# A change to a kernel

A Trainium2 kernel in Tile for eight cores. Each change is traced through the code before it is run; then its result is given, and at the end why.

## The inputs

From the reference program:

~~~python
kernel_name = 'mk_audio_tower_d1_tok_audfeat768_r4_2f3e78'
~~~

The reference program's inputs, by name, type and shape, before any split over the cores:

~~~text
x: bfloat16 [4, 750, 192]
L0_tok_gamma: bfloat16 [192]
L0_tok_beta: bfloat16 [192]
L0_tok_w: bfloat16 [192]
L0_tok_b: bfloat16 [1]
L0_attn_Wq: bfloat16 [192, 192]
L0_attn_Wk: bfloat16 [192, 192]
L0_attn_Wv: bfloat16 [192, 192]
L0_attn_Wproj: bfloat16 [192, 192]
L0_ffn_Wg: bfloat16 [192, 8]
L0_ffn_W1: bfloat16 [8, 192, 768]
L0_ffn_b1: bfloat16 [8, 768]
L0_ffn_W2: bfloat16 [8, 768, 192]
L0_ffn_b2: bfloat16 [8, 192]
~~~

## The kernel

This version passes the check below.

~~~python
import contextlib
import numpy as np
import ml_dtypes
import concourse.bass as bass
import concourse.tile as tile
from concourse import mybir
F32 = mybir.dt.float32
BF = mybir.dt.bfloat16
F16 = mybir.dt.float16
U32 = mybir.dt.uint32
OP = mybir.AluOpType
ACTF = mybir.ActivationFunctionType
NB, N, D, KEEP = 4, 750, 192, 525
PT, NCH = 125, 6
NH, HD = 12, 16
C = 528
Q = 264
E, DF, NM = 8, 768, 6
DG = D + 16
class Half:
    def __init__(self, name, j0, n, T, chunks):
        self.name, self.j0, self.n, self.T, self.TP, self.chunks = name, j0, n, T, n // T, chunks
HA = Half("A", 0, 128, 1, (0, 1))
HB = Half("B", 128, 136, 2, (2, 3, 4))
def input_shard_spec():
    return {"x": (("core_a", "core_b"), None, None)}
def _consts():
    bf = ml_dtypes.bfloat16
    fold = np.zeros((128, 128), np.float32)
    for k in range(128):
        for m in range(128):
            if k // 32 == m // 32 and k % 16 == m % 16:
                fold[k, m] = 1
    i2 = np.concatenate([np.eye(64), np.eye(64)], 0).astype(np.float32)
    perm = np.zeros((192, 384), np.float32)
    for h in range(NH):
        base = (h // 4) * 128 + (h % 4) * 32
        for d in range(HD):
            perm[h * 16 + d, base + d] = 1
            if d % 2 == 0:
                perm[h * 16 + d + 1, base + 16 + d] = -1
            else:
                perm[h * 16 + d - 1, base + 16 + d] = 1
    permk = np.zeros((128, 768), np.float32)
    permk[:96, :384] = perm[:96]
    permk[:96, 384:] = perm[96:]
    io8 = np.tile(np.arange(8, dtype=np.float32)[None], (128, 1))
    cb = np.concatenate([permk, fold, i2, io8], 1).astype(bf)
    tab = np.zeros((8, 128, 592), np.float16)
    cs = np.zeros((8, 128, C), np.float32)
    freq = 1.0 / 10000.0 ** (np.arange(8, dtype=np.float32) / 8)
    for pid in range(8):
        h = pid % 2
        pos = np.arange(C) ^ h
        tab[pid, :, :C] = pos
        tab[pid, :, C:] = pos[:128, None] <= (2 * np.arange(64) + h)[None, :]
        ang = pos[None, :].astype(np.float32) * freq[:, None].astype(np.float32)
        for s in range(4):
            for d in range(16):
                cs[pid, 32 * s + d] = np.cos(ang[d // 2])
                cs[pid, 32 * s + 16 + d] = np.sin(ang[d // 2])
    return cb, tab, cs
def weave(*plan):
    for gen, k in plan:
        i = 0
        while k is None or i < k:
            if next(gen, "end") == "end":
                break
            i += 1
def run(gen):
    for _ in gen:
        pass
def kernel(tc, ins, outs):
    nc = tc.nc
    out = outs[0]
    cb_np, tab_np, cs_np = _consts()
    d_cb = nc.inline_tensor(cb_np, name="cst_bf")
    d_tab = nc.inline_tensor(tab_np, name="cst_tab")
    d_cs = nc.inline_tensor(cs_np, name="cst_cs")
    MM = nc.tensor.matmul
    st = contextlib.ExitStack()
    with st:
        con = st.enter_context(tc.sbuf_pool(name="con", bufs=1))
        wk = st.enter_context(tc.sbuf_pool(name="wk", bufs=1))
        ps = st.enter_context(tc.psum_pool(name="ps", bufs=1))
        def sbank(p, name):
            return ps.tile([p, 512], F32, name=name, tag="s", bufs=4)
        def bank(p, name, tag):
            return ps.tile([p, 512], F32, name=name, tag=tag, bufs=1)
        everyA = con.tile([HA.TP, 8, D], BF, name="everyA")
        everyB = con.tile([HB.TP, 2, 8, D], BF, name="everyB")
        xg = con.tile([PT, NCH, DG], BF, name="xg")
        x = xg[:, :, 0:D]
        xsrc = ins["x"][0].rearrange("(c p) d -> p c d", p=PT)
        nc.sync.dma_start(out=x[:, 0:3, :], in_=xsrc[:, 0:3, :])
        nc.scalar.dma_start(out=x[:, 3:6, :], in_=xsrc[:, 3:6, :])
        gcol = con.tile([96, 2, 2], BF, name="gcol")
        nc.sync.dma_start(out=gcol[:, 0, :], in_=ins["L0_tok_gamma"][:].rearrange("(k p) -> p k", p=96))
        nc.sync.dma_start(out=gcol[:, 1, :], in_=ins["L0_tok_w"][:].rearrange("(k p) -> p k", p=96))
        wgn = con.tile([96, 2, 8], BF, name="wgn")
        nc.sync.dma_start(out=wgn[:], in_=ins["L0_ffn_Wg"][:, :].rearrange("(k p) e -> p k e", p=96))
        pid = nc.sync.partition_id()
        cb = con.tile([128, cb_np.shape[1]], BF, name="cb")
        wqkv = {}
        for nm in ("Wk", "Wq", "Wv", "Wproj"):
            wqkv[nm] = con.tile([96, 2, D], BF, name=nm)
        def wload(nm):
            nc.sync.dma_start(out=wqkv[nm][:], in_=ins["L0_attn_" + nm][:, :].rearrange("(k p) d -> p k d", p=96))
        wload("Wk")
        nc.sync.dma_start(out=cb[:], in_=d_cb[:, :])
        tab = con.tile([128, 592], F16, name="tab")
        nc.sync.dma_start(out=tab[:], in_=d_tab[bass.ds(pid, 1), :, :].rearrange("a p f -> (a p) f"))
        wload("Wq")
        wload("Wv")
        cs = con.tile([128, C], F32, name="cs")
        nc.sync.dma_start(out=cs[:], in_=d_cs[bass.ds(pid, 1), :, :].rearrange("a p f -> (a p) f"))
        wload("Wproj")
        b2s = con.tile([8, D], BF, name="b2s")
        nc.sync.dma_start(out=b2s[:], in_=ins["L0_ffn_b2"][:, :])
        w1a = con.tile([128, E, DF], BF, name="w1a")
        w1b = con.tile([128, E, DF], BF, name="w1b")
        w2 = con.tile([128, E, NM, D], BF, name="w2")
        for g in range(4):
            es = slice(2 * g, 2 * g + 2)
            nc.sync.dma_start(out=w1a[:, es, :], in_=ins["L0_ffn_W1"][es, 0:128, :].rearrange("e p f -> p e f"))
            nc.sync.dma_start(out=w1b[0:64, es, :], in_=ins["L0_ffn_W1"][es, 128:192, :].rearrange("e p f -> p e f"))
            for e in (2 * g, 2 * g + 1):
                nc.sync.dma_start(out=w2[:, e, :, :], in_=ins["L0_ffn_W2"][e].rearrange("(m p) d -> p m d", p=128))
        perm = cb[:96, 0:768].rearrange("p (k f) -> p k f", k=2)
        fold = cb[:, 768:896]
        i2 = cb[:, 896:960]
        iota8 = cb[:, 960:968]
        iota = tab[:PT, 0:C]
        mask = tab[:, C:C + 64]
        ident = con.tile([128, 128], BF, name="ident")
        nc.gpsimd.memset(ident[:], 0.0)
        nc.gpsimd.affine_select(out=ident[:], in_=ident[:], pattern=[[1, 128]], compare_op=OP.not_equal,
                                fill=1.0, base=0, channel_multiplier=-1)
        warm = con.tile([1, 8], F32, name="warm")
        nc.vector.memset(warm[:], 0.0)
        nc.scalar.activation(out=warm[:], in_=warm[:], func=ACTF.Erf)
        dummy = con.tile([128, 512], BF, name="dummy")
        nc.vector.memset(dummy[:], 0.0)
        onesb = con.tile([128, 128], BF, name="onesb")
        nc.vector.memset(onesb[:], 1.0)
        mones = con.tile([PT, 1], BF, name="mones")
        nc.vector.memset(mones[:], -1.0)
        nc.vector.memset(w1b[64:128, 0:4, :], 0.0)
        mhalf = con.tile([128, NCH], F32, name="mhalf")
        nc.vector.memset(mhalf[:], -0.5)
        identf = con.tile([PT, PT], F32, name="identf")
        nc.gpsimd.tensor_copy(out=identf[:], in_=ident[:PT, :PT])
        rbase = con.tile([PT, NCH], F32, name="rbase")
        nc.gpsimd.iota(rbase[:], pattern=[[PT, NCH]], base=0, channel_multiplier=1, allow_small_or_imprecise_dtypes=True)
        vx = con.tile([128, 5, NH, 32], BF, name="vx")
        xn2s = {}
        for H in (HA, HB):
            xn2s[H] = con.tile([H.TP, H.T, 256], BF, name="xn2" + H.name)
        front = tc.manual_schedule(engines={mybir.EngineType.PE, mybir.EngineType.Activation, mybir.EngineType.DVE, mybir.EngineType.Pool})
        front.__enter__()
        pw = bank(128, "pwarm", "z")
        def busy(k):
            for _ in range(k):
                MM(pw[:], lhsT=dummy[:, 0:128], rhs=dummy[:], start=True, stop=True)
        busy(5)
        def heat(p, k, w=512):
            for _ in range(k):
                MM(p[:, 0:w], lhsT=dummy[:, 0:p.shape[0]], rhs=dummy[:, 0:w], start=True, stop=True)
        xt = con.tile([96, 2, N], BF, name="xt")
        gw32 = wk.tile([96, 2], F32, name="gw32")
        gwr = wk.tile([96, 2, 2], BF, name="gwr")
        bst = wk.tile([PT, NCH, 6], F32, name="bst")
        mv = wk.tile([PT, NCH, 2], F32, name="mv")
        for hf in range(2):
            p = [sbank(96, "pxt") for _ in range(2)]
            for c in range(3):
                for io in range(2):
                    MM(p[io][:, PT * c:PT * c + PT], lhsT=x[:, 3 * hf + c, 96 * io:96 * io + 96], rhs=ident[:PT, :PT], start=True, stop=True)
            for io in range(2):
                nc.scalar.copy(out=xt[:, io, 375 * hf:375 * hf + 375], in_=p[io][:, 0:375])
            for c in range(3):
                nc.vector.bn_stats(out=bst[:, 3 * hf + c, :], in_=x[:, 3 * hf + c, :])
            if hf == 0:
                nc.vector.tensor_tensor(out=gw32[:], in0=gcol[:, 0, :], in1=gcol[:, 1, :], op=OP.mult)
                nc.vector.tensor_copy(out=gwr[:, :, 0], in_=gw32[:])
                nc.vector.tensor_tensor(out=gwr[:, :, 1], in0=gw32[:], in1=gwr[:, :, 0], op=OP.subtract)
            busy(2)
        for c in range(NCH):
            nc.vector.bn_aggr(out=mv[:, c, :], in_=bst[:, c, :])
        pd = bank(PT, "pd", "m")
        for c in [NCH] + list(range(NCH)):
            for io in range(2):
                l = xt[:, io, PT * c:PT * c + PT] if c < NCH else onesb[:96, 0:PT]
                MM(pd[:, 2 * c:2 * c + 2], lhsT=l, rhs=gwr[:, io, :], start=(io == 0), stop=(io == 1))
        busy(4)
        ve = wk.tile([PT, NCH], F32, name="ve")
        nc.vector.tensor_scalar(out=ve[:], in0=mv[:, :, 1], scalar1=1e-5, scalar2=None, op0=OP.add)
        rv = wk.tile([PT, NCH], F32, name="rv")
        nc.vector.reciprocal(out=rv[:], in_=ve[:])
        dcp = wk.tile([PT, NCH + 1, 2], F32, name="dcp")
        nc.vector.tensor_copy(out=dcp[:].rearrange("p a b -> p (a b)"), in_=pd[:, 0:14])
        ds = wk.tile([PT, NCH + 1], F32, name="ds")
        nc.vector.tensor_tensor(out=ds[:], in0=dcp[:, :, 0], in1=dcp[:, :, 1], op=OP.add)
        nd = wk.tile([PT, NCH], F32, name="nd")
        nc.vector.scalar_tensor_tensor(out=nd[:], in0=mv[:, :, 0], scalar=ds[:, NCH:NCH + 1], in1=ds[:, 0:NCH], op0=OP.mult, op1=OP.subtract)
        dr = wk.tile([PT, NCH], F32, name="dr")
        nc.vector.scalar_tensor_tensor(out=dr[:], in0=nd[:], scalar=-1.0, in1=rv[:], op0=OP.mult, op1=OP.mult)
        ab = wk.tile([PT, NCH], F32, name="ab")
        nc.vector.scalar_tensor_tensor(out=ab[:], in0=nd[:], scalar=-1.0, in1=nd[:], op0=OP.mult, op1=OP.max)
        key = wk.tile([PT, NCH], F32, name="key")
        nc.vector.tensor_tensor(out=key[:], in0=ab[:], in1=dr[:], op=OP.mult)
        nkey = wk.tile([PT, NCH], F32, name="nkey")
        nc.vector.tensor_scalar(out=nkey[:], in0=key[:], scalar1=-1.0, scalar2=None, op0=OP.mult)
        def split(dst, src):
            nc.vector.tensor_copy(out=dst[:, :, 0:8], in_=src)
            nc.vector.tensor_tensor(out=dst[:, :, 8:16], in0=src, in1=dst[:, :, 0:8], op=OP.subtract)
        pg = bank(96, "pg", "Y")
        for k in range(2):
            MM(pg[:, 0:8], lhsT=onesb[:96, 0:96], rhs=wgn[:, k, :], start=(k == 0), stop=(k == 1))
        wgc = wk.tile([96, 2, 8], F32, name="wgc")
        nc.vector.scalar_tensor_tensor(out=wgc[:], in0=pg[:, 0:8].unsqueeze(1).to_broadcast([96, 2, 8]), scalar=-1.0 / D, in1=wgn[:], op0=OP.mult, op1=OP.add)
        wgh = wk.tile([96, 2, 16], BF, name="wgh")
        split(wgh, wgc[:])
        wpt = con.tile([96, 2, DG], BF, name="wpt")
        rstd = wk.tile([PT, NCH], F32, name="rstd")
        nc.gpsimd.tensor_tensor(out=rstd[:], in0=ve[:], in1=mhalf[:PT, :], op=OP.pow)
        nmr = wk.tile([PT, NCH], F32, name="nmr")
        nc.gpsimd.tensor_tensor(out=nmr[:], in0=mv[:, :, 0], in1=rstd[:], op=OP.mult)
        nc.gpsimd.tensor_scalar(out=nmr[:], in0=nmr[:], scalar1=-1.0, scalar2=None, op0=OP.mult)
        nc.gpsimd.memset(vx[:], 1.0)
        kps = [sbank(PT, "kps") for _ in range(2)]
        kv = [k[:].rearrange("p (c b) -> p c b", b=128)[:, :, 0:PT] for k in kps]
        for c in reversed(range(NCH)):
            MM(kv[c // 4][:, c % 4, :], lhsT=key[:, c:c + 1].to_broadcast([PT, PT]), rhs=identf[:], start=True, stop=True)
        sbc = wk.tile([PT, NCH, PT], F32, name="sbc")
        xn = con.tile([PT, NCH, D], BF, name="xn")
        def norm(c):
            nc.scalar.activation(out=xn[:, c, :], in_=x[:, c, :], func=ACTF.Identity, bias=nmr[:, c:c + 1], scale=rstd[:, c:c + 1])
        norm(0)
        nc.scalar.copy(out=sbc[:, 4:6, :], in_=kv[1][:, 0:2, :])
        norm(1)
        nc.scalar.copy(out=sbc[:, 0:4, :], in_=kv[0])
        G = wk.tile([PT, NCH, NCH, PT], BF, name="G")
        U = wk.tile([PT, NCH, PT], BF, name="U")
        acc = wk.tile([PT, NCH], F32, name="acc")
        for c in reversed(range(NCH)):
            nc.vector.tensor_scalar(out=G[:, c, c:NCH, :], in0=sbc[:, c:NCH, :], scalar1=key[:, c:c + 1], scalar2=0.0,
                                    op0=OP.is_gt, op1=OP.add, accum_out=acc[:, c:c + 1])
        for lo in (3, 0):
            for c in range(lo, lo + 3):
                nc.scalar.activation(out=U[:, c, :], in_=sbc[:, c, :], func=ACTF.Sign, bias=nkey[:, c:c + 1])
            nc.scalar.activation(out=U[:, lo:lo + 3, :], in_=U[:, lo:lo + 3, :], func=ACTF.Square)
            nc.gpsimd.affine_select(out=U[:, lo:lo + 3, :], in_=U[:, lo:lo + 3, :], pattern=[[0, 3], [1, PT]], compare_op=OP.is_gt, fill=0.0, base=0, channel_multiplier=-1)
        for c in range(2, NCH):
            norm(c)
        nc.gpsimd.memset(w1b[64:128, 4:8, :], 0.0)
        nc.sync.dma_start(out=w1b[64:65, :, :], in_=ins["L0_ffn_b1"][:, :].unsqueeze(0))
        for H in (HA, HB):
            nc.gpsimd.memset(xn2s[H][:, :, 192:193], 1.0)
            nc.gpsimd.memset(xn2s[H][:, :, 193:256], 0.0)
        def stack_w(nm):
            w = wqkv[nm]
            p = [sbank(96, "pw") for _ in range(2)]
            o = con.tile([96, 2, 384], BF, name="st" + nm)
            for io in range(2):
                for k in range(2):
                    MM(p[io][:, 0:384], lhsT=w[:, k, 96 * io:96 * io + 96], rhs=perm[:, k, :], start=(k == 0), stop=(k == 1))
                nc.scalar.copy(out=o[:, io, :], in_=p[io][:, 0:384])
            return o
        def transpose_w(nm, o, tag):
            p = bank(96, "pt" + nm, tag)
            for io in range(2):
                for k in range(2):
                    MM(p[:, 192 * io + 96 * k:192 * io + 96 * k + 96], lhsT=wqkv[nm][:, k, 96 * io:96 * io + 96], rhs=ident[:96, :96], start=True, stop=True)
            nc.scalar.copy(out=o, in_=p[:, 0:384].rearrange("p (a b) -> p a b", a=2))
        wks = stack_w("Wk")
        wqs = stack_w("Wq")
        wvt = con.tile([96, 2, D], BF, name="wvt")
        transpose_w("Wv", wvt[:], "h")
        transpose_w("Wproj", wpt[:, :, 0:D], "Y")
        pr = bank(PT, "pr", "m")
        for k in range(2):
            for ko in range(2):
                MM(pr[:96, 32 + 16 * k:48 + 16 * k], lhsT=wqkv["Wproj"][:, ko, 96 * k:96 * k + 96], rhs=wgh[:, ko, :], start=(ko == 0), stop=(ko == 1))
        for c in range(NCH):
            for io in range(2):
                MM(pr[:, 128 + 16 * c:144 + 16 * c], lhsT=xt[:, io, PT * c:PT * c + PT], rhs=wgh[:, io, :], start=(io == 0), stop=(io == 1))
        first = True
        for c in reversed(range(NCH)):
            for c2 in range(c + 1, NCH):
                MM(pr[:, c2:c2 + 1], lhsT=G[:, c, c2, :], rhs=mones[:], start=first, stop=False, skip_group_check=True)
                first = False
            if c == 1:
                busy(1)
                for cc_ in (3, 4, 5, 0, 1, 2):
                    MM(pr[:, cc_:cc_ + 1], lhsT=U[:, cc_, :], rhs=mones[:], start=False, stop=False, skip_group_check=True)
            elif c:
                busy(1 if c > 3 else 2 if c == 2 else 1)
        busy(2)
        rb = wk.tile([PT, NCH], F32, name="rb")
        nc.vector.tensor_tensor(out=rb[:], in0=acc[:], in1=rbase[:], op=OP.add)
        rank = wk.tile([PT, NCH], F32, name="rank")
        nc.vector.tensor_tensor(out=rank[:], in0=pr[:, 0:NCH], in1=rb[:], op=OP.add)
        P = con.tile([PT, NCH, C], BF, name="P")
        for lo, hi in ((0, 256), (256, C)):
            for c in range(NCH):
                nc.vector.tensor_scalar(out=P[:, c, lo:hi], in0=iota[:, lo:hi], scalar1=rank[:, c:c + 1], scalar2=None, op0=OP.is_equal)
        front.__exit__(None, None, None)
        xnt = con.tile([96, 2, C], BF, name="xnt")
        kt = con.tile([128, 3, C], BF, name="kt")
        qt = con.tile([128, 3, Q], BF, name="qt")
        def permute(H):
            c0, nc_ = 2 * H.j0, 2 * H.n
            if H is HA:
                p = [sbank(96, "px") for _ in range(2)]
                for c in range(NCH):
                    for io in range(2):
                        MM(p[io][:, 0:nc_], lhsT=xn[:, c, 96 * io:96 * io + 96], rhs=P[:, c, c0:c0 + nc_], start=(c == 0), stop=(c == NCH - 1))
                nc.scalar.copy(out=xnt[:, 0, c0:c0 + nc_], in_=p[0][:, 0:nc_])
                nc.scalar.copy(out=xnt[:, 1, c0:c0 + nc_], in_=p[1][:, 0:nc_])
                heat(bank(128, "heat", "z"), 2)
                return
            p = [bank(96, "px", "m"), bank(96, "px", "h")]
            for io in range(2):
                for c in range(NCH):
                    MM(p[io][:, 0:nc_], lhsT=xn[:, c, 96 * io:96 * io + 96], rhs=P[:, c, c0:c0 + nc_], start=(c == 0), stop=(c == NCH - 1))
                    if c == 2:
                        yield
                nc.scalar.copy(out=xnt[:, io, c0:c0 + nc_], in_=p[io][:, 0:nc_])
                yield
        def qkv(H):
            c0, nc_, n = 2 * H.j0, 2 * H.n, H.n
            p = sbank(128, "pqa") if H is HA else bank(128, "pqa", "z")
            for j in range(3):
                for io in range(2):
                    MM(p[:, n * j:n * j + n], lhsT=wqs[:, io, 128 * j:128 * j + 128], rhs=xnt[:, io, c0:c0 + nc_:2], start=(io == 0), stop=(io == 1))
            qa = wk.tile([128, 3, n], BF, name="qa", tag="qa", bufs=2)
            nc.vector.tensor_tensor(out=qa[:], in0=p[:, 0:3 * n].rearrange("p (a b) -> p a b", a=3),
                                    in1=cs[:, c0:c0 + nc_:2].unsqueeze(1).to_broadcast([128, 3, n]), op=OP.mult)
            yield
            for j in range(3):
                p = bank(128, "pk", "m") if H is HB and j == 0 else sbank(128, "pk")
                for io in range(2):
                    MM(p[:, 0:nc_], lhsT=wks[:, io, 128 * j:128 * j + 128], rhs=xnt[:, io, c0:c0 + nc_], start=(io == 0), stop=(io == 1))
                nc.vector.tensor_tensor(out=kt[:, j, c0:c0 + nc_], in0=p[:, 0:nc_], in1=cs[:, c0:c0 + nc_], op=OP.mult)
            yield
            pf = bank(128, "pq", "z")
            MM(pf[:, 0:3 * n], lhsT=fold, rhs=qa[:].rearrange("p a b -> p (a b)"), start=True, stop=True)
            nc.scalar.copy(out=qt[:, :, H.j0:H.j0 + n], in_=pf[:, 0:3 * n].rearrange("p (a b) -> p a b", a=3))
            yield
            pv = bank(128, "pvv", "Y") if H is HA else sbank(128, "pvv")
            for i, c in enumerate(H.chunks[:2]):
                for io in range(2):
                    MM(pv[:, D * i:D * i + D], lhsT=xnt[:, io, 128 * c:128 * c + 128], rhs=wvt[:, io, :], start=(io == 0), stop=(io == 1))
            for i, c in enumerate(H.chunks[:2]):
                nc.scalar.copy(out=vx[:, c, :, 0:16], in_=pv[:, D * i:D * i + D].rearrange("p (h d) -> p h d", h=NH))
            if len(H.chunks) > 2:
                pv = bank(128, "pv4", "z")
                for io in range(2):
                    MM(pv[0:16, 0:D], lhsT=xnt[:, io, 512:528], rhs=wvt[:, io, :], start=(io == 0), stop=(io == 1))
                nc.scalar.copy(out=vx[0:16, 4, :, 0:16], in_=pv[0:16, 0:D].rearrange("p (h d) -> p h d", h=NH))
            yield
        def router_terms():
            wpg = wk.tile([96, 2, 8], F32, name="wpg")
            nc.vector.reduce_sum(out=wpg[:], in_=pr[:96, 32:64].rearrange("p (k s e) -> p k e s", k=2, s=2), axis=mybir.AxisListType.X)
            split(wpt[:, :, D:DG], wpg[:])
            xwg = wk.tile([PT, NCH, 8], F32, name="xwg")
            nc.vector.reduce_sum(out=xwg[:], in_=pr[:, 128:224].rearrange("p (k s e) -> p k e s", k=NCH, s=2), axis=mybir.AxisListType.X)
            split(xg[:, :, D:DG], xwg[:])
        def behind(inst, first):
            tc.add_manual_dep(inst.ins, first.ins.name, mybir.DependencyInfo(mybir.DependencyClass.NoSync, mybir.DependencyReason.DATA), reason="order")
        def attention(H, S):
            n = H.n
            last = H.chunks[-1]
            todo = [(c, sp) for c in range(last + 1) for sp in range(2)]
            def geo(c):
                q0 = max(H.j0, 64 * c)
                return q0, H.j0 + n - q0, (128 if c < 4 else 16)
            def weights(c, sp):
                q0, m, nk = geo(c)
                p = [sbank(128, "psc") for _ in range(2)]
                for j in range(3):
                    for s in range(2):
                        r = 32 * (2 * sp + s)
                        MM(p[s][:nk, j * m:j * m + m], lhsT=kt[r:r + 32, j, 128 * c:128 * c + nk], rhs=qt[r:r + 32, j, q0:q0 + m], start=True, stop=True)
                w32s = []
                for s in range(2):
                    w32 = wk.tile([128, 3, m], F32, name="w32", tag="w32", bufs=6)
                    nc.scalar.activation(out=w32[:nk].rearrange("p a b -> p (a b)"), in_=p[s][:nk, 0:3 * m], func=ACTF.Erf, scale=0.25)
                    w32s.append(w32)
                return c, w32s
            def finish(c, w32s):
                q0, m, nk = geo(c)
                ws = []
                dg = min(64, m) if 64 * c >= H.j0 else 0
                for w32 in w32s:
                    w = wk.tile([128, 3, m], BF, name="w", tag="w", bufs=12)
                    if m > dg:
                        eng = nc.gpsimd if H is HA else nc.vector
                        i = eng.tensor_scalar(out=w[:nk, :, dg:m], in0=w32[:nk, :, dg:m], scalar1=1.0, scalar2=None, op0=OP.add)
                        if "after" in S and H is HB:
                            behind(i, S["after"])
                    if dg:
                        i = nc.vector.scalar_tensor_tensor(out=w[:nk, :, 0:dg], in0=w32[:nk, :, 0:dg], scalar=1.0,
                                                           in1=mask[:nk, 0:dg].unsqueeze(1).to_broadcast([nk, 3, dg]), op0=OP.add, op1=OP.mult)
                        if "after" in S:
                            behind(i, S["after"])
                    ws.append(w)
                return ws
            def av(c, ws):
                if "Y" not in S:
                    S["Y"] = bank(128, "Y", "Y")
                Y = S["Y"]
                q0, m, nk = geo(c)
                for j in range(3):
                    for sl in range(4):
                        MM(Y[32 * sl:32 * sl + 32, j * n + q0 - H.j0:j * n + n], lhsT=vx[:nk, c, 4 * j + sl, :], rhs=ws[sl][:nk, j, :],
                           start=(c == 0 and j == 0), stop=(c == last), tile_position=(0, 32 * sl), skip_group_check=True)
            held = []
            kept = []
            def score(keep=False):
                if todo:
                    kept.append(weights(*todo.pop(0)))
                    if not keep:
                        late()
            def late():
                while kept:
                    held.append(finish(*kept.pop(0)))
            done = []
            def mix():
                if len(held) >= 2:
                    av(len(done), held.pop(0) + held.pop(0))
                    done.append(1)
            return score, mix, late
        def chain_begin(H, S):
            T, TP = H.T, H.TP
            h = bank(TP, "hps", "h")
            S["h"] = h
            for t in range(T):
                for c in range(NCH):
                    a = 2 * (H.j0 + t)
                    MM(h[:, DG * t:DG * t + DG], lhsT=P[:, c, a:a + 2 * T * (TP - 1) + 1:2 * T], rhs=xg[:, c, :],
                       start=(t == 0 and c == 0), stop=False, skip_group_check=True)
                yield
        def chain(H, S, heats):
            T, TP, n, nm = H.T, H.TP, H.n, H.name
            Y = S["Y"]
            ysb = wk.tile([128, 3, n], BF, name="ysb" + nm)
            nc.scalar.copy(out=ysb[:].rearrange("p a b -> p (a b)"), in_=Y[:, 0:3 * n])
            yield
            pt = [bank(TP, "pty", "m" if t == 0 else "Y") for t in range(T)]
            heat(pt[0], heats[0])
            for t in range(T):
                for j in range(3):
                    MM(pt[t][:, 128 * j:128 * j + 128], lhsT=ysb[:, j, t::T], rhs=ident[:], start=True, stop=True)
            den = wk.tile([TP, T, NH], F32, name="den" + nm)
            pv = [pt[t][:, 0:384].rearrange("p (h x) -> p h x", x=32) for t in range(T)]
            for t in range(T):
                nc.vector.tensor_scalar(out=den[:, t, :], in0=pv[t][:, :, 16], scalar1=1e-6, scalar2=None, op0=OP.max)
            rec = wk.tile([TP, T, NH], F32, name="rec" + nm)
            nc.vector.reciprocal(out=rec[:], in_=den[:])
            yn = wk.tile([TP, T, D], BF, name="yn" + nm)
            for t in range(T):
                nc.vector.tensor_tensor(out=yn[:, t, :].rearrange("p (h d) -> p h d", h=NH), in0=pv[t][:, :, 0:16],
                                        in1=rec[:, t, :].unsqueeze(2).to_broadcast([TP, NH, 16]), op=OP.mult)
            yield
            p = bank(96, "pyt", "z" if H is HA else "m")
            heat(p, heats[1])
            for k in range(2):
                for t in range(T):
                    o = n * k + TP * t
                    MM(p[:, o:o + TP], lhsT=yn[:, t, 96 * k:96 * k + 96], rhs=ident[:TP, :TP], start=True, stop=True)
            yt = wk.tile([96, 2, n], BF, name="yt" + nm)
            nc.scalar.copy(out=yt[:].rearrange("p a b -> p (a b)"), in_=p[:, 0:2 * n])
            yield
            h = S["h"]
            for t in range(T):
                for k in range(2):
                    MM(h[:, DG * t:DG * t + DG], lhsT=yt[:, k, TP * t:TP * t + TP], rhs=wpt[:, k, :], start=False, stop=(k == 1), skip_group_check=True)
            bs = wk.tile([TP, T, 6], F32, name="bs" + nm)
            mv2 = wk.tile([TP, T, 2], F32, name="mv2" + nm)
            for t in range(T):
                nc.vector.bn_stats(out=bs[:, t, :], in_=h[:, DG * t:DG * t + D])
            for t in range(T):
                nc.vector.bn_aggr(out=mv2[:, t, :], in_=bs[:, t, :])
            ve2 = wk.tile([TP, T], F32, name="ve2" + nm)
            nc.vector.tensor_scalar(out=ve2[:], in0=mv2[:, :, 1], scalar1=1e-5, scalar2=None, op0=OP.add)
            rs2 = wk.tile([TP, T], F32, name="rs2" + nm)
            nc.gpsimd.tensor_tensor(out=rs2[:], in0=ve2[:], in1=mhalf[:TP, 0:T], op=OP.pow)
            hv = h[:, 0:DG * T].rearrange("p (t c) -> p t c", t=T)
            lg = wk.tile([TP, T, 8], F32, name="lg" + nm)
            nc.vector.reduce_sum(out=lg[:], in_=hv[:, :, D:DG].rearrange("p t (s e) -> p t e s", s=2), axis=mybir.AxisListType.X)
            hsb = con.tile([TP, T, D], F32, name="hsb" + nm)
            S["hsb"] = hsb
            nc.scalar.copy(out=hsb[:], in_=hv[:, :, 0:D])
            m8 = wk.tile([TP, T, 8], F32, name="m8" + nm)
            ix = wk.tile([TP, T, 8], U32, name="ix" + nm)
            for t in range(T):
                nc.vector.max(out=m8[:, t, :], in_=lg[:, t, :])
            for t in range(T):
                nc.vector.max_index(out=ix[:, t, :], in_max=m8[:, t, :], in_values=lg[:, t, :])
            df = wk.tile([TP, T], F32, name="df" + nm)
            nc.vector.tensor_tensor(out=df[:], in0=m8[:, :, 0], in1=m8[:, :, 1], op=OP.subtract)
            ixf = wk.tile([TP, T, 2], F32, name="ixf" + nm)
            nc.vector.tensor_copy(out=ixf[:], in_=ix[:, :, 0:2])
            eq = wk.tile([TP, T, 2, 8], F32, name="eq" + nm)
            nc.vector.tensor_tensor(out=eq[:], in0=ixf[:].unsqueeze(3).to_broadcast([TP, T, 2, 8]),
                                    in1=iota8[:TP, :].unsqueeze(1).unsqueeze(1).to_broadcast([TP, T, 2, 8]), op=OP.is_equal)
            dz = wk.tile([TP, T], F32, name="dz" + nm)
            idz = nc.vector.tensor_tensor(out=dz[:], in0=df[:], in1=rs2[:], op=OP.mult)
            sg = wk.tile([TP, 2, T], F32, name="sg" + nm)
            nc.scalar.activation(out=sg[:, 0, :], in_=dz[:], func=ACTF.Sigmoid)
            nc.scalar.activation(out=sg[:, 1, :], in_=dz[:], func=ACTF.Sigmoid, scale=-1.0)
            xn2 = xn2s[H]
            for t in range(T):
                ixn = nc.vector.tensor_scalar(out=xn2[:, t, 0:192], in0=hsb[:, t, :], scalar1=mv2[:, t, 0:1], scalar2=rs2[:, t:t + 1], op0=OP.subtract, op1=OP.mult)
                behind(ixn, idz)
            cwa = wk.tile([TP, T, 2, 8], F32, name="cwa" + nm)
            cw = wk.tile([TP, T, 8], BF, name="cw" + nm)
            nc.vector.tensor_tensor(out=cwa[:], in0=eq[:], in1=sg[:].rearrange("p i t -> p t i").unsqueeze(3).to_broadcast([TP, T, 2, 8]), op=OP.mult)
            nc.vector.tensor_tensor(out=cw[:], in0=cwa[:, :, 0, :], in1=cwa[:, :, 1, :], op=OP.add)
            yield
            dg = con.tile([TP, T, E, TP], BF, name="dg" + nm)
            xe = con.tile([128, E, 2, n], BF, name="xe" + nm)
            S["xe"] = xe
            for e0 in range(0, E, 2):
                eng = nc.vector if e0 == 0 else nc.gpsimd
                i = eng.tensor_tensor(out=dg[:, :, e0:e0 + 2, :], in0=cw[:, :, e0:e0 + 2].unsqueeze(3).to_broadcast([TP, T, 2, TP]),
                                  in1=ident[:TP, :TP].unsqueeze(1).unsqueeze(1).to_broadcast([TP, T, 2, TP]), op=OP.mult)
                if e0 == 0:
                    S["dg"] = i
            for e in range(E):
                p = bank(128, "pe", "m") if e % 2 == 0 else sbank(128, "pe") if H is HA else bank(128, "pe", "Y")
                for i in range(2):
                    for t in range(T):
                        o = n * i + TP * t
                        MM(p[:, o:o + TP], lhsT=xn2[:, t, 128 * i:128 * i + 128], rhs=dg[:, t, e, :], start=True, stop=True)
                o = xe[:, e].rearrange("p a b -> p (a b)")
                if e % 2 == 0:
                    nc.scalar.copy(out=o, in_=p[:, 0:2 * n])
                else:
                    nc.vector.tensor_copy(out=o, in_=p[:, 0:2 * n])
                if e == 1:
                    p = bank(8, "pct", "m" if H is HA else "Y")
                    for t in range(T):
                        MM(p[:, TP * t:TP * t + TP], lhsT=cw[:, t, :], rhs=ident[:TP, :TP], start=True, stop=True)
                    cwt = con.tile([8, n], BF, name="cwt" + nm)
                    S["cwt"] = cwt
                    nc.vector.tensor_copy(out=cwt[:], in_=p[:, 0:n])
                if e % 2 == 1:
                    yield
        def moe(H, S):
            T, TP, n, nm = H.T, H.TP, H.n, H.name
            xe, hsb = S["xe"], S["hsb"]
            hT = {}
            def up(e):
                p = [sbank(128, "hp") for _ in range(2)]
                h = wk.tile([128, NM, n], BF, name="hT", tag="hT", bufs=3)
                for m in range(NM):
                    for k in range(2):
                        for c in range(2):
                            w = (w1a if k == 0 else w1b)[:, e, 128 * m + 64 * c:128 * m + 64 * c + 64]
                            r = xe[:, e, k, :]
                            MM(p[m // 3][64 * c:64 * c + 64, n * (m % 3):n * (m % 3) + n], lhsT=w, rhs=r, start=(m % 3 == 0 and k == 0), stop=(k == 1),
                               tile_position=(0, 64 * c), skip_group_check=True)
                    if m % 2 == 1 and m < 5:
                        yield
                nc.scalar.activation(out=h[:, 0:3, :].rearrange("p a b -> p (a b)"), in_=p[0][:, 0:3 * n], func=ACTF.Relu)
                if H is HA and e > 2:
                    nc.scalar.activation(out=h[:, 3:6, :].rearrange("p a b -> p (a b)"), in_=p[1][:, 0:3 * n], func=ACTF.Relu)
                else:
                    nc.vector.tensor_scalar(out=h[:, 3:6, :].rearrange("p a b -> p (a b)"), in0=p[1][:, 0:3 * n], scalar1=0.0, scalar2=None, op0=OP.max)
                hT[e] = h
            def down(e):
                h = hT[e]
                if e == 0:
                    S["z"] = bank(128, "z", "z")
                z = S["z"]
                for g in range(0, NM, 2):
                    for m, d in ((g, 0), (g, 1), (g + 1, 0), (g + 1, 1), (g, 2), (g + 1, 2)):
                        o = 64 * (d if d < 2 else m % 2)
                        zz = z[o:o + 64, 0:n] if d < 2 else z[o:o + 64, n:2 * n]
                        MM(zz, lhsT=w2[:, e, m, 64 * d:64 * d + 64], rhs=h[:, m, :], start=(e == 0 and m == 0 and d < 2), stop=False,
                           tile_position=(0, o), skip_group_check=True)
                    if g < 4:
                        yield
            yield from up(0)
            yield
            for e in range(1, E):
                yield from up(e)
                yield
                yield from down(e - 1)
                yield
            yield from down(E - 1)
            z = S["z"]
            for d in range(3):
                o = 64 * (d % 2)
                zz = z[o:o + 64, 0:n] if d < 2 else z[o:o + 64, n:2 * n]
                MM(zz, lhsT=b2s[:, 64 * d:64 * d + 64], rhs=S["cwt"][:], start=False, stop=True, tile_position=(0, o), skip_group_check=True)
            yield "z"
            zs = wk.tile([128, 2, n], BF, name="zs" + nm)
            nc.scalar.copy(out=zs[:, 0, :], in_=z[:, 0:n])
            nc.vector.tensor_copy(out=zs[:, 1, :], in_=z[:, n:2 * n])
            fin = con.tile([TP, T, D], BF, name="fin" + nm)
            p = bank(TP, "pf", "m")
            for t in range(T):
                MM(p[:, D * t:D * t + 128], lhsT=zs[:, 0, TP * t:TP * t + TP], rhs=ident[:], start=True, stop=True)
                MM(p[:, D * t + 128:D * t + 192], lhsT=zs[:, 1, TP * t:TP * t + TP], rhs=i2, start=True, stop=True)
            nc.vector.tensor_tensor(out=fin[:].rearrange("p a b -> p (a b)"), in0=p[:, 0:D * T], in1=hsb[:].rearrange("p a b -> p (a b)"), op=OP.add)
            S["fin"] = fin
            yield
        with tc.collective(replica_groups=[list(range(8))], shared_outs=[everyA[:], everyB[:]], sems=2) as cc:
            SA, SB = {}, {}
            middle = tc.manual_schedule(engines={mybir.EngineType.PE})
            middle.__enter__()
            run(permute(HA))
            pB, qA, qB = permute(HB), qkv(HA), qkv(HB)
            warmer = []
            def newheat(tag):
                warmer.append(bank(128, "heat", tag))
            def onheat():
                heat(warmer[-1], 1)
            def latew():
                SB["after"] = SA["dg"]
                late()
                del SB["after"]
            def go(*gens):
                for g in gens:
                    if callable(g):
                        g()
                    else:
                        next(g, None)
            PA, VA, _ = attention(HA, SA)
            PB, VB, late = attention(HB, SB)
            cA, cB = chain(HA, SA, (0, 0, 0, 0)), chain(HB, SB, (0, 0, 0, 0))
            mA = moe(HA, SA)
            router_terms()
            hA, hB = chain_begin(HA, SA), chain_begin(HB, SB)
            steps = {"a": cA, "b": cB, "p": pB, "t": qA, "q": qB, "S": PA, "W": VA, "P": PB, "V": VB, "M": mA, "g": hA, "h": hB, "n": lambda: newheat("m"), "N": lambda: newheat("Y"), "K": lambda: PB(True), "w": latew, "d": onheat}
            for one in ("ttpptppStSqSgSWWaqaqNddPPaddPaddPVqhKhnddaVKwMMMVPaPMMMVaPPMMMaVMMM"
                        "bMbMMMbMMMbMMMMMMMMMMMMMMMMbMbMMMbMMMb"):
                with tc.high_priority(200) if one in "abW" else contextlib.nullcontext():
                    go(steps[one])
            run(cA)
            run(cB)
            while next(mA) != "z":
                pass
            mb = moe(HB, SB)
            for _ in range(3):
                next(mb)
            run(mA)
            inc = cc.remote_dma_broadcast_einops(everyA[:], SA["fin"][:, 0, :], remote_sem=cc.sems[0], repeat="R p f -> S p R f")
            for _ in range(11):
                next(mb)
            cc.wait_inc(cc.sems[0], inc, acquire=[everyA[:]])
            nc.sync.dma_start(out=out[:, 0:256, :].rearrange("b (p h) d -> p b (h d)", h=2), in_=everyA[:].rearrange("p (b h) d -> p b (h d)", h=2))
            run(mb)
            inc = 0
            for t in range(2):
                inc += cc.remote_dma_broadcast_einops(everyB[:, t], SB["fin"][:, t, :], remote_sem=cc.sems[1], repeat="R p f -> S p R f")
            middle.__exit__(None, None, None)
            cc.wait_inc(cc.sems[1], inc, acquire=[everyB[:]])
        for t in range(2):
            eng = nc.sync if t == 0 else nc.scalar
            eng.dma_start(out=out[:, 256:524, :].rearrange("b (p t h) d -> t p b (h d)", t=2, h=2)[t], in_=everyB[0:67, t].rearrange("p (b h) d -> p b (h d)", h=2))
        nc.sync.dma_start(out=out[:, 524, :].unsqueeze(0), in_=everyB[67:68, 0, 0:8:2, :])
~~~

## The check

Each version is built for the chip and then run in the instruction-level simulator with its race detector on. The run must end, and the outputs must be finite and agree with the reference within bounds. A version can fail by a data race, a semaphore race, a deadlock, NaN or inf, wrong values, a read of memory that it has not written, or a refusal by the build. The simulator fills memory that was never written with NaN and refuses most reads of bytes that still belong to an earlier tile. Tile gives a tile its slot at its first write; tiles of one tag take their slots in the order in which the code first writes them, while other ready work may be reordered; a deadlock over slots is found when the kernel is built. The race detector takes semaphore waits and drains, with what follows from them, as order. Queue order serves between TensorE's matmuls and transposes, except in the row-tile case below; on another engine it does not order a compute instruction's write after an earlier compute instruction's read, whatever the distance. It also counts as data races, when nothing orders them, two engines on one PSUM bank and 32-partition quadrant, reads included; two matmuls from different row tiles of one tiling mode into one bank and quadrant; and two Pool instructions in which different Q7 cores both read or both write the same 16 partitions, the cores being counted from each operand's start partition. A wait on an engine's compute instruction covers its earlier compute instructions. Most reads of SBUF or PSUM bytes last written under another tensor's name are refused, padding included.

## Change 1, to the kernel above

~~~diff
--- before.py
+++ after.py
@@ -348,14 +348,14 @@
             MM(pf[:, 0:3 * n], lhsT=fold, rhs=qa[:].rearrange("p a b -> p (a b)"), start=True, stop=True)
             nc.scalar.copy(out=qt[:, :, H.j0:H.j0 + n], in_=pf[:, 0:3 * n].rearrange("p (a b) -> p a b", a=3))
             yield
-            pv = bank(128, "pvv", "Y") if H is HA else sbank(128, "pvv")
+            pv = bank(128, "pvv", "Y" if H is HA else "z")
             for i, c in enumerate(H.chunks[:2]):
                 for io in range(2):
                     MM(pv[:, D * i:D * i + D], lhsT=xnt[:, io, 128 * c:128 * c + 128], rhs=wvt[:, io, :], start=(io == 0), stop=(io == 1))
             for i, c in enumerate(H.chunks[:2]):
                 nc.scalar.copy(out=vx[:, c, :, 0:16], in_=pv[:, D * i:D * i + D].rearrange("p (h d) -> p h d", h=NH))
             if len(H.chunks) > 2:
-                pv = bank(128, "pv4", "z")
+                pv = bank(128, "pv4", "m")
                 for io in range(2):
                     MM(pv[0:16, 0:D], lhsT=xnt[:, io, 512:528], rhs=wvt[:, io, :], start=(io == 0), stop=(io == 1))
                 nc.scalar.copy(out=vx[0:16, 4, :, 0:16], in_=pv[0:16, 0:D].rearrange("p (h d) -> p h d", h=NH))
@@ -637,7 +637,7 @@
             router_terms()
             hA, hB = chain_begin(HA, SA), chain_begin(HB, SB)
             steps = {"a": cA, "b": cB, "p": pB, "t": qA, "q": qB, "S": PA, "W": VA, "P": PB, "V": VB, "M": mA, "g": hA, "h": hB, "n": lambda: newheat("m"), "N": lambda: newheat("Y"), "K": lambda: PB(True), "w": latew, "d": onheat}
-            for one in ("ttpptppStSqSgSWWaqaqNddPPaddPaddPVqhKhnddaVKwMMMVPaPMMMVaPPMMMaVMMM"
+            for one in ("ttpptppStSqSgSWWaqaqNddPPaddPaPVKqhKdaVwMMMhPVaPMMMVaPPMMMaVMMM"
                         "bMbMMMbMMMbMMMMMMMMMMMMMMMMbMbMMMbMMMb"):
                 with tc.high_priority(200) if one in "abW" else contextlib.nullcontext():
                     go(steps[one])
~~~

### Trace

1. The hunks, in order.
   - `qkv`, V projection for HB: `pvv` moves from the four-slot tag "s" to tag "z" (HA stays on "Y").
   - `qkv`, chunk 4: `pv4` moves from tag "z" to tag "m".
   - Schedule string: `PaddPVqhKhnddaVKwMMMVPaP` becomes `PaPVKqhKdaVwMMMhPVaP`. This drops two `d`, the `n` and a further `d`, moves the first `V` before the last `q`, and moves the second `h` after the first `MMM`.

2. `pvv` on "z". Banks there have bufs=1. Earlier users of "z" are `pwarm`, the A heat, `pqa` of HB (1st `q`), `pq` of HB (3rd `q`) and `pyt` of HA (3rd `a`). The string up to that point runs `WWaqaqNddPPaddPaPVKq`, so the 3rd `a` comes before the 4th `q`. The reader of `pyt` is `nc.scalar.copy(out=yt...)` in that same step, and it needs no later PE work. Two chunks of 192 columns give 384 of 512, inside one bank. The next "z" tile is `z` in `down(0)`, after the copies. That closes on the copy lines.

3. `pv4` on "m". The earlier user is `pty` of HA (2nd `a`), whose readers `den` and `yn` sit in that step. The next is `pe` for e=0 at the 5th `a`, after the 4th `q`. The former `n` tile on "m" is gone. `pv4` is written by its matmuls and read only on partitions 0:16. It closes.

4. Does the earlier `V` read `vx` bytes not yet written? The first `V` of HB is `av(0, ...)`, which reads `vx[:, 0]`, filled by the 4th `t` (HA chunks 0 and 1). The second `V` reads chunk 1. The third reads chunk 2, after the 4th `q`. No early read.

5. Counts for HB. `todo` has 10 items: four `P`, two `K`, then `P`, `P`, `PP` make 10. `held` is 4 at the first `V` and 2 after it. The second `V` takes it to 0, and `w` adds the two kept items. `P` then makes 3, and the third `V` takes 2. Five `V` calls serve c = 0..4. `latew` reads `SA["dg"]`, set by the 5th `a`, which stands right before `Vw`. All consistent.

6. The second `h` comes after `MMM`. HB's `hps` is first written at the first `h`, after the 4th `a` has emitted `hsb` and `lg`, the readers of HA's "h" tile. The second `h` fills t=1, before any `b` reads the tile. It closes.

7. The remaining `d`. `onheat` runs `heat(warmer[-1], 1)`. `newheat` is called only by `N` and `n`; the new string has one `N` and no `n`. So `warmer[-1]` is the tile from `newheat("Y")`, tag "Y", bufs=1, at every `d`, including the one in `KqhKda`. Does anything claim tag "Y" between? The first `V` does: with `held` at 4, `mix` calls `av`, and `S["Y"] = bank(128, "Y", "Y")` is created and written by its matmuls. In the kernel before the change, `n` came after that `V`, so the following `dd` wrote a tile of tag "m".

8. The order on PE. `middle = tc.manual_schedule(engines={mybir.EngineType.PE})` encloses the string, so PE instructions keep the written order:
   - `Ndd`, `dd`: heat matmuls into the "Y" heat tile.
   - `V`: first write of HB's `Y`, needing the only "Y" slot.
   - `d`: one more heat matmul into the old "Y" heat tile.

   A tile's release depends on all its accessors, so the heat tile is released only after the last `d`. That `d` stands behind `V` on PE, and `V` waits for that release.

9. Could another route free the slot? HB's `Y` must stay through the five `V` calls and the `ysb` copy, and the heat tile has its first write before it, so they cannot swap. `tc.high_priority(200)` wraps only `a`, `b` and `W`, neither `V` nor `d`; even so, manual order on PE leaves the `d` no way forward. The cycle is `V` → release of heat → `d` → `V`, on every schedule.

10. Weighing. The tag moves for `pvv` and `pv4`, the earlier `V` and the later `h` show no fault. The stray `d` on a "Y" tile whose successor is already needed gives a certain circular wait, met when slots are allotted during the build, before any simulated access could race or read stale bytes. The forecast is a deadlock over the "Y" slot.

Verdict before the run: it deadlocks (chance of passing: 4 in 100).

### Result

The version deadlocked.

~~~text
concourse.bass_interp.DeadlockException: Deadlock detected!
Tile Y_742 (needed by I-743, InstMatmult from kernel.py::417) is waiting for a slot of tag 'Y' (without tag= or offset=, a tile's tag is its name) of pool 'ps' (bufs=1); all of that tag's slots are held by heat_634.
If the tiles on a line above must be live at the same time, raise bufs= for their tag or give some of them another tag.
Core 0, ins I-744, InstMatmult from kernel.py::417 deadlocked waiting for instruction I-743, InstMatmult from kernel.py::417 to start in instruction I-744
Core 0, ins I-745, InstMatmult from kernel.py::417 deadlocked waiting for instruction I-743, InstMatmult from kernel.py::417 to start in instruction I-745
Core 0, ins I-747, InstMatmult from kernel.py::417 deadlocked waiting for instruction I-745, InstMatmult from kernels/tile_own_b
~~~

## Trying a fix

Steps 7 to 9 found it: Y_742, needed by I-743, is HB's `Y` at the first `V`, and heat_634 is the tile of `N`, still owed the `d` in `KqhKda`. That `d` needs its own tile on "m", as before the change.

~~~diff
--- before.py
+++ after.py
@@ -638,5 +638,5 @@
             hA, hB = chain_begin(HA, SA), chain_begin(HB, SB)
             steps = {"a": cA, "b": cB, "p": pB, "t": qA, "q": qB, "S": PA, "W": VA, "P": PB, "V": VB, "M": mA, "g": hA, "h": hB, "n": lambda: newheat("m"), "N": lambda: newheat("Y"), "K": lambda: PB(True), "w": latew, "d": onheat}
-            for one in ("ttpptppStSqSgSWWaqaqNddPPaddPaPVKqhKdaVwMMMhPVaPMMMVaPPMMMaVMMM"
+            for one in ("ttpptppStSqSgSWWaqaqNddPPaddPaPVKqhKndaVwMMMhPVaPMMMVaPPMMMaVMMM"
                         "bMbMMMbMMMbMMMMMMMMMMMMMMMMbMbMMMbMMMb"):
                 with tc.high_priority(200) if one in "abW" else contextlib.nullcontext():
~~~

With `n` before the last `d`, all accesses to the "Y" heat tile precede the first `V`, so `Y` gets its slot. The new heat tile on "m" follows `pv4`, whose only reader is the scalar copy in the same `q`, and precedes `pe` at the 5th `a`; neither waits for later PE work. Counts of `P`, `K`, `V` and `w` stay. The remaining risk is a fault in the moved steps that the build deadlock hid. Chance of passing: 91 in 100.

The patched version passed the check.

The pass confirms that moving the last `d` to a new tag "m" tile breaks the cycle, and that this tile fits between `pv4` and `pe`; the patched version was not run on a chip. The patch cures the fault and keeps that heat matmul. It gives up one part of the change, the dropped `n`, and adds a tile on the one-slot tag "m". The tag moves and the moved steps passed together, none tested alone.

## Why change 1 failed

The deciding rule is Tile's: a tile gives up its slot only after all its accessors, while `manual_schedule` with PE listed keeps the matmuls in written order. Where PE also makes the first write of its successor, a tile of a one-slot tag therefore may have no PE use behind that write.

On a chip. The build stops while the instructions are being ordered, so no program exists and nothing reaches a chip.

The trace in hindsight. The forecast was right, by the real cause. Steps 7 and 8 decided it.

Step 1 is false in "moves the first `V` before the last `q`": the old string already has `PVq`. What moved there is `K`: from `hKh` and `VKw` to `VKqhK`. Step 4 ("the earlier `V`") and step 10 repeat it. Step 1 also leaves out that the third `V` now follows its `P` (`MMMVPaP` to `MMMhPVaP`). Step 2's list of "Earlier users" leaves out HA's `pq`, also on "z". Step 6 names only `hsb` and `lg` as the readers of HA's "h" tile; `bn_stats` reads it too, in the same 4th `a`, so the order it argues still holds.

The recount of step 5 holds: ten items, `held` at 4, 2, 0. The patched version's pass, with both tag moves and the later `h` unchanged, bears out steps 2, 3 and 6 for this check; on tag "m" it has one tile more than step 3 counted.

To carry over. When a hand-written PE order is edited and a tile-creating step is dropped or moved, recompute which tile each later use of the shared handle reaches, and check that no such use follows the first write of the next tile of a one-slot tag.
